# A change to a kernel

A Trainium2 kernel in Tile for eight cores. Each change is traced through the code before it is run; then its result is given, and at the end why.

## The inputs

From the reference program:

~~~python
kernel_name = 'mk_macaron_d1_jaxref_r8_043eac'
_drawn_inputs = setup_float32
def setup_float32(seed: int=0):
    np.random.seed(seed)
    _w = jnp.asarray
    def _L0_attn_setup():
        import jax, jax.numpy as jnp
        import numpy as np
        from jax import lax
        N_EMBD = 128
        N_HEAD = 16
        HEAD_DIM = N_EMBD // N_HEAD
        EPS = 1e-06
        B, T = (4, 256)
        def _feature_map(x):
            return jax.nn.elu(x) + 1.0
        key = jax.random.key(0)
        ks = jax.random.split(key, 5)
        scale = 1.0 / np.sqrt(N_EMBD)
        return {'x': jax.random.normal(ks[0], (B, T, N_EMBD), jnp.float32), 'W_attn': jax.random.normal(ks[1], (N_EMBD, 3 * N_EMBD), jnp.float32) * scale, 'b_attn': jax.random.normal(ks[2], (3 * N_EMBD,), jnp.float32) * 0.01, 'W_proj': jax.random.normal(ks[3], (N_EMBD, N_EMBD), jnp.float32) * scale, 'b_proj': jax.random.normal(ks[4], (N_EMBD,), jnp.float32) * 0.01}
    _L0_attn_in = _L0_attn_setup()
    def _L0_ffn_setup():
        import jax, jax.numpy as jnp
        import numpy as np
        B, S = (4, 64)
        H = 128
        I = 352
        E = 8
        K = 2
        IS = 176
        key = jax.random.key(0)
        ks = jax.random.split(key, 8)
        def init(k, shape, fan_in):
            return (jax.random.normal(k, shape, jnp.float32) / np.sqrt(fan_in)).astype(jnp.float32)
        return {'hidden_states': jax.random.normal(ks[0], (B, S, H), jnp.float32), 'gate_w': init(ks[1], (H, E), H), 'Wg': init(ks[2], (E, H, I), H), 'Wu': init(ks[3], (E, H, I), H), 'Wd': init(ks[4], (E, I, H), I), 'Sg': init(ks[5], (H, IS), H), 'Su': init(ks[6], (H, IS), H), 'Sd': init(ks[7], (IS, H), IS)}
    _L0_ffn_in = _L0_ffn_setup()
    _d = {'L0_attn_x': _L0_attn_in['x'], 'L0_attn_W_attn': _L0_attn_in['W_attn'], 'L0_attn_b_attn': _L0_attn_in['b_attn'], 'L0_attn_W_proj': _L0_attn_in['W_proj'], 'L0_attn_b_proj': _L0_attn_in['b_proj'], 'L0_ffn_gate_w': _L0_ffn_in['gate_w'], 'L0_ffn_Wg': _L0_ffn_in['Wg'], 'L0_ffn_Wu': _L0_ffn_in['Wu'], 'L0_ffn_Wd': _L0_ffn_in['Wd'], 'L0_ffn_Sg': _L0_ffn_in['Sg'], 'L0_ffn_Su': _L0_ffn_in['Su'], 'L0_ffn_Sd': _L0_ffn_in['Sd']}
    _x0 = _d['L0_attn_x']
    _d['L0_attn_x'] = jax.random.normal(jax.random.fold_in(jax.random.key(0), 1), (32, 256, 128), dtype=_x0.dtype)
    del _x0
    return _d
def setup_float32(seed=0):
    import zlib
    import numpy as np
    out = dict(_drawn_inputs(seed))
    spreads = {}
    factors = {'L0_attn_b_attn': 3.526, 'L0_attn_b_proj': 3.795}
    for name, (base, spread) in spreads.items():
        noise = np.random.default_rng([zlib.crc32(name.encode()), seed]).standard_normal(out[name].shape)
        drawn = base * np.exp(spread * noise) if base else spread * noise
        out[name] = jnp.asarray(drawn.astype(out[name].dtype))
    for name, factor in factors.items():
        out[name] = (out[name] * factor).astype(out[name].dtype)
    return out
def setup_inputs():
    return {k: jnp.asarray(v).astype(jnp.bfloat16) for k, v in setup_float32(0).items()}
~~~

## The kernel

This version passes the check below. Lines that stand in the diff are not repeated here, as marked.

~~~python
from concourse import bass, mybir
F32 = mybir.dt.float32
BF = mybir.dt.bfloat16
ALU = mybir.AluOpType
ACT = mybir.ActivationFunctionType
AX = mybir.AxisListType
def input_shard_spec():
    return {"L0_attn_x": (("core_a", "core_b", "hbm"), None, None)}
def kernel(tc, ins, outs):
    nc = tc.nc
    out = outs[0]
    x_d = ins["L0_attn_x"]
    E, H, I = ins["L0_ffn_Wg"].shape
    IS = ins["L0_ffn_Sg"].shape[1]
    NTOK = x_d.shape[0] * x_d.shape[1]
    NT = NTOK // 128
    NB = NT // 2
    EI = E * I
# ... lines 19 to 87 stand in the diff
        nc.vector.tensor_sub(out=gc[:], in0=gw[:], in1=pgw[:])
        gch = cst.tile([128, E], BF, name="gch")
        nc.vector.tensor_copy(out=gch[:], in_=gc[:])
        gcl = cst.tile([128, E], BF, name="gcl")
        nc.vector.tensor_sub(out=gcl[:], in0=gc[:], in1=gch[:])
        cross = {}
        for t in range(NR):
# ... lines 95 to 106 stand in the diff
            st = wk.tile([128, 2, 6], F32, name="st")
            mv = wk.tile([128, 2, 2], F32, name="mv")
            for i in range(2):
                nc.vector.bn_stats(out=st[:, i, :], in_=src[:, i, :])
            for i in range(2):
                nc.vector.bn_aggr(out=mv[:, i, :], in_=st[:, i, :])
            ve = wk.tile([128, 2], F32, name="ve")
            nc.gpsimd.tensor_scalar_add(out=ve[:], in0=mv[:, :, 1], scalar1=1e-5)
            rs = wk.tile([128, 2], F32, name="rs")
            nc.gpsimd.tensor_tensor(out=rs[:], in0=ve[:], in1=mhalf[:], op=ALU.pow)
            return mv, rs
        def apply_ln(eng, dst, src, mv, rs):
# ... lines 119 to 334 stand in the diff
~~~

## The check

Each version is built for the chip and then run in the instruction-level simulator with its race detector on. The run must end, and the outputs must be finite and agree with the reference within bounds. A version can fail by a data race, a semaphore race, a deadlock, NaN or inf, wrong values, a read of memory that it has not written, or a refusal by the build. The simulator fills memory that was never written with NaN and refuses most reads of bytes that still belong to an earlier tile. Tile gives a tile its slot at its first write; tiles of one tag take their slots in the order in which the code first writes them, while other ready work may be reordered; a deadlock over slots is found when the kernel is built.

## Change 1, to the kernel above

~~~diff
--- before.py
+++ after.py
@@ -19,69 +19,54 @@
     TOT = EI + IS
     NI = (TOT + 127) // 128
     NR = EI // 128
+    PAD = NI * 128
+    NS = NI // 2
     NH, HD = 16, 8
     from contextlib import ExitStack
     with ExitStack() as es:
         cst = es.enter_context(tc.tile_pool(name="cst", bufs=1))
-        wk = es.enter_context(tc.tile_pool(name="wk", bufs=3))
-        hp = es.enter_context(tc.tile_pool(name="hp", bufs=4))
+        wk = es.enter_context(tc.tile_pool(name="wk", bufs=2))
+        xp = es.enter_context(tc.tile_pool(name="xp", bufs=3))
+        hp = es.enter_context(tc.tile_pool(name="hp", bufs=6))
+        sgp = es.enter_context(tc.tile_pool(name="sgp", bufs=14))
         pg = es.enter_context(tc.tile_pool(name="pg", bufs=2, space=bass.MemoryType.PSUM))
         pu = es.enter_context(tc.tile_pool(name="pu", bufs=2, space=bass.MemoryType.PSUM))
         po = es.enter_context(tc.tile_pool(name="po", bufs=1, space=bass.MemoryType.PSUM))
         pm = es.enter_context(tc.tile_pool(name="pm", bufs=3, space=bass.MemoryType.PSUM))
+        dr = es.enter_context(tc.tile_pool(name="dr", bufs=3, space=bass.MemoryType.DRAM))
         xb = cst.tile([128, NT, 128], BF, name="xb")
-        dr = es.enter_context(tc.tile_pool(name="dr", bufs=3, space=bass.MemoryType.DRAM))
         xf = x_d[:, :, :].flatten_outer_dims().rearrange("(t p) h -> p t h", p=128)
-        nc.sync.dma_start(out=xb[:, 0:2, :], in_=xf[:, 0:2, :])
-        Wg = cst.tile([128, TOT], BF, name="Wg")
-        Wu = cst.tile([128, TOT], BF, name="Wu")
+        Wg = cst.tile([128, PAD], BF, name="Wg")
+        Wu = cst.tile([128, PAD], BF, name="Wu")
         Wd = cst.tile([128, NI, 128], BF, name="Wd")
         gw = cst.tile([128, E], BF, name="gw")
         Wa = cst.tile([128, 3 * H], BF, name="Wa")
         Wp = cst.tile([128, H], BF, name="Wp")
-        ba = cst.tile([2, 3 * H], BF, name="ba")
-        bp = cst.tile([1, H], BF, name="bp")
+        ba = cst.tile([128, 3 * H], BF, name="ba")
+        bp = cst.tile([128, H], BF, name="bp")
+        nc.sync.dma_start(out=xb[:, 0:2, :], in_=xf[:, 0:2, :])
+        nc.scalar.dma_start(out=gw[:], in_=ins["L0_ffn_gate_w"][:, :])
+        nc.sync.dma_start(out=xb[:, 2:NT, :], in_=xf[:, 2:NT, :])
         nc.scalar.dma_start(out=Wg[:, 0:EI].rearrange("h (e i) -> h e i", e=E),
                             in_=ins["L0_ffn_Wg"][:, :, :].rearrange("e h i -> h e i"))
-        nc.sync.dma_start(out=gw[:], in_=ins["L0_ffn_gate_w"][:, :])
-        nc.sync.dma_start(out=xb[:, 2:NT, :], in_=xf[:, 2:NT, :])
         nc.sync.dma_start(out=Wu[:, 0:EI].rearrange("h (e i) -> h e i", e=E),
                           in_=ins["L0_ffn_Wu"][:, :, :].rearrange("e h i -> h e i"))
-        nc.scalar.dma_start(out=Wd[:, 0:NR, :],
-                            in_=ins["L0_ffn_Wd"][:, :, :].flatten_outer_dims().rearrange("(t p) h -> p t h", p=128))
         nc.sync.dma_start(out=Wg[:, EI:TOT], in_=ins["L0_ffn_Sg"][:, :])
         nc.sync.dma_start(out=Wu[:, EI:TOT], in_=ins["L0_ffn_Su"][:, :])
-        nc.sync.dma_start(out=Wd[:, NR, :], in_=ins["L0_ffn_Sd"][0:128, :])
-        nc.sync.dma_start(out=Wd[0:IS - 128, NR + 1, :], in_=ins["L0_ffn_Sd"][128:IS, :])
-        nc.sync.dma_start(out=Wa[:], in_=ins["L0_attn_W_attn"][:, :])
-        nc.sync.dma_start(out=Wp[:], in_=ins["L0_attn_W_proj"][:, :])
-        nc.gpsimd.memset(ba[:], 1.0)
-        nc.sync.dma_start(out=ba[0:1, :], in_=ins["L0_attn_b_attn"][:].rearrange("(o f) -> o f", o=1))
-        nc.sync.dma_start(out=bp[:], in_=ins["L0_attn_b_proj"][:].rearrange("(o f) -> o f", o=1))
         ident = cst.tile([128, 128], BF, name="ident")
         nc.gpsimd.memset(ident[:], 1.0)
         nc.gpsimd.affine_select(out=ident[:], in_=ident[:], pattern=[[-1, 128]], compare_op=ALU.is_equal,
                                 fill=0.0, base=0, channel_multiplier=1)
         mhalf = cst.tile([128, 2], F32, name="mhalf")
         nc.gpsimd.memset(mhalf[:], -0.5)
-        tri = cst.tile([128, 128], BF, name="tri")
-        nc.gpsimd.memset(tri[:], 1.0)
-        nc.gpsimd.affine_select(out=tri[:], in_=tri[:], pattern=[[1, 128]], compare_op=ALU.is_ge,
-                                fill=0.0, base=0, channel_multiplier=-1)
-        bd = cst.tile([128, NH], F32, name="bd")
-        nc.gpsimd.memset(bd[:], 1.0)
-        nc.gpsimd.affine_select(out=bd[:], in_=bd[:], pattern=[[-HD, NH]], compare_op=ALU.is_ge,
-                                fill=0.0, base=0, channel_multiplier=1)
-        nc.gpsimd.affine_select(out=bd[:], in_=bd[:], pattern=[[HD, NH]], compare_op=ALU.is_ge,
-                                fill=0.0, base=HD - 1, channel_multiplier=-1)
-        jm = cst.tile([128, 4], F32, name="jm")
-        nc.vector.tensor_reduce(out=jm[:], in_=bd[:].rearrange("p (g j) -> p j g", j=4), op=ALU.add, axis=AX.X)
-        ones = cst.tile([2, 256], BF, name="ones")
-        nc.gpsimd.memset(ones[:], 1.0)
-        mone = cst.tile([128, 1], F32, name="mone")
-        nc.gpsimd.memset(mone[:], -1.0)
         jmat = cst.tile([128, 128], BF, name="jmat")
-        nc.gpsimd.memset(jmat[:], 1.0 / 128)
+        nc.vector.memset(jmat[:], 1.0 / 128)
+        warm = cst.tile([128, 1], F32, name="warm")
+        nc.scalar.activation(out=warm[:], in_=mhalf[:, 0:1], func=ACT.Silu)
+        NCP = 3
+        ccp = [cst.tile([128, 2, 128], BF, name=f"ccp{k}") for k in range(NCP)]
+        for k in range(NCP):
+            nc.vector.memset(ccp[k][:], 0.0)
         pgw = pm.tile([128, E], F32, name="pgw", tag="m")
         nc.tensor.matmul(pgw[:], jmat[:], gw[:], start=True, stop=True)
         gc = cst.tile([128, E], F32, name="gc")
@@ -95,12 +80,47 @@
             e0, e1 = (128 * t) // I, (128 * t + 127) // I
             if e0 != e1:
                 cross[t] = (e0, e1, e1 * I - 128 * t)
+        cidx = {t: k for k, t in enumerate(cross)}
         Wx = cst.tile([128, max(1, len(cross)), 2, 128], BF, name="Wx")
-        nc.gpsimd.memset(Wx[:], 0.0)
-        for k, (t, (e0, e1, sp)) in enumerate(cross.items()):
-            nc.gpsimd.tensor_copy(out=Wx[:, k, 0, 0:sp], in_=Wu[:, 128 * t:128 * t + sp])
-            nc.gpsimd.tensor_copy(out=Wx[:, k, 1, sp:128], in_=Wu[:, 128 * t + sp:128 * t + 128])
-        cidx = {t: k for k, t in enumerate(cross)}
+        bd = cst.tile([128, NH], F32, name="bd")
+        jm = cst.tile([128, 4], F32, name="jm")
+        tri = cst.tile([128, 128], BF, name="tri")
+        ones = cst.tile([128, 256], BF, name="ones")
+        mone = cst.tile([128, 1], F32, name="mone")
+        def late_setup():
+            nc.vector.memset(Wx[:], 0.0)
+            nc.vector.memset(Wg[:, TOT:PAD], 0.0)
+            nc.vector.memset(Wu[:, TOT:PAD], 0.0)
+            nc.vector.memset(Wd[:, NI - 1, :], 0.0)
+            nc.vector.memset(ba[:], 0.0)
+            nc.vector.memset(ba[32:33, 0:2 * H], 1.0)
+            nc.vector.memset(bp[:], 0.0)
+            nc.vector.memset(ones[:], 1.0)
+            nc.vector.memset(mone[:], -1.0)
+            nc.scalar.dma_start(out=Wd[:, 0:NR, :],
+                                in_=ins["L0_ffn_Wd"][:, :, :].flatten_outer_dims().rearrange("(t p) h -> p t h", p=128))
+            nc.sync.dma_start(out=Wd[:, NR, :], in_=ins["L0_ffn_Sd"][0:128, :])
+            nc.sync.dma_start(out=Wd[0:IS - 128, NR + 1, :], in_=ins["L0_ffn_Sd"][128:IS, :])
+            yield
+            for k, (t, (e0, e1, sp)) in enumerate(cross.items()):
+                nc.gpsimd.tensor_copy(out=Wx[:, k, 0, 0:sp], in_=Wu[:, 128 * t:128 * t + sp])
+                nc.gpsimd.tensor_copy(out=Wx[:, k, 1, sp:128], in_=Wu[:, 128 * t + sp:128 * t + 128])
+            yield
+            nc.sync.dma_start(out=Wa[:], in_=ins["L0_attn_W_attn"][:, :])
+            nc.sync.dma_start(out=Wp[:], in_=ins["L0_attn_W_proj"][:, :])
+            nc.sync.dma_start(out=ba[0:1, :], in_=ins["L0_attn_b_attn"][:].rearrange("(o f) -> o f", o=1))
+            nc.sync.dma_start(out=bp[0:1, :], in_=ins["L0_attn_b_proj"][:].rearrange("(o f) -> o f", o=1))
+            nc.gpsimd.memset(tri[:], 1.0)
+            nc.gpsimd.affine_select(out=tri[:], in_=tri[:], pattern=[[1, 128]], compare_op=ALU.is_ge,
+                                    fill=0.0, base=0, channel_multiplier=-1)
+            yield
+            nc.gpsimd.memset(bd[:], 1.0)
+            nc.gpsimd.affine_select(out=bd[:], in_=bd[:], pattern=[[-HD, NH]], compare_op=ALU.is_ge,
+                                    fill=0.0, base=0, channel_multiplier=1)
+            nc.gpsimd.affine_select(out=bd[:], in_=bd[:], pattern=[[HD, NH]], compare_op=ALU.is_ge,
+                                    fill=0.0, base=HD - 1, channel_multiplier=-1)
+            nc.vector.tensor_reduce(out=jm[:], in_=bd[:].rearrange("p (g j) -> p j g", j=4), op=ALU.add, axis=AX.X)
+        X0 = [xb[:, 2 * b:2 * b + 2, :] for b in range(NB)]
         X1 = [cst.tile([128, 2, 128], F32, name=f"x1_{b}") for b in range(NB)]
         X2 = [cst.tile([128, 2, 128], F32, name=f"x2_{b}") for b in range(NB)]
         def stats(src):
@@ -119,216 +139,270 @@
             for i in range(2):
                 eng.tensor_scalar(out=dst[:, i, :], in0=src[:, i, :], scalar1=mv[:, i, 0:1],
                                   scalar2=rs[:, i:i + 1], op0=ALU.subtract, op1=ALU.mult)
-        def prep(src, raw):
+        npre = [0]
+        def prep(src, raw, res, first=False):
             mv, rs = stats(src)
+            yield
             hi = wk.tile([128, 2, 128], BF, name="hi")
-            pt = pm.tile([128, 2, 256], BF, name="pt", tag="m")
-            xT = wk.tile([128, 2, 256], BF, name="xT")
-            pl = pm.tile([128, 2, E], F32, name="pl", tag="m")
+            xT = xp.tile([128, 2, 256], BF, name="xT")
             if raw:
+                pt = pm.tile([128, 2, 256], BF, name="pt", tag="m")
+                for i in range(2):
+                    nc.tensor.transpose(pt[:, 1, 128 * i:128 * i + 128], src[:, i, :], ident[:])
                 apply_ln(nc.vector, hi, src, mv, rs)
-                for i in range(2):
-                    nc.tensor.transpose(pt[:, 1, 128 * i:128 * i + 128], src[:, i, :], ident[:])
+                yield
                 for i in range(2):
                     nc.tensor.transpose(pt[:, 0, 128 * i:128 * i + 128], hi[:, i, :], ident[:])
                 nc.scalar.copy(out=xT[:], in_=pt[:])
+                res["xT"] = xT
+                yield
+                pl = pm.tile([128, 2, E], F32, name="pl", tag="m")
                 for i in range(2):
                     xs = xT[:, 1, 128 * i:128 * i + 128]
                     nc.tensor.matmul(pl[:, i, :], xs, gch[:], start=True, stop=False)
                     nc.tensor.matmul(pl[:, i, :], xs, gcl[:], start=False, stop=True)
             else:
                 xn = wk.tile([128, 2, 128], F32, name="xn")
-                apply_ln(nc.vector, xn, src, mv, rs)
+                apply_ln(nc.gpsimd, xn, src, mv, rs)
+                yield
                 nc.gpsimd.tensor_copy(out=hi[:], in_=xn[:])
                 lo = wk.tile([128, 2, 128], BF, name="lo")
                 nc.gpsimd.tensor_sub(out=lo[:], in0=xn[:], in1=hi[:])
+                yield
+                pt = pm.tile([128, 2, 256], BF, name="pt", tag="m")
                 for i in range(2):
                     nc.tensor.transpose(pt[:, 0, 128 * i:128 * i + 128], hi[:, i, :], ident[:])
                 for i in range(2):
                     nc.tensor.transpose(pt[:, 1, 128 * i:128 * i + 128], lo[:, i, :], ident[:])
                 nc.scalar.copy(out=xT[:], in_=pt[:])
+                res["xT"] = xT
+                yield
+                pl = pm.tile([128, 2, E], F32, name="pl", tag="m")
                 for i in range(2):
                     nc.tensor.matmul(pl[:, i, :], xT[:, 0, 128 * i:128 * i + 128], gw[:], start=True, stop=False)
                     nc.tensor.matmul(pl[:, i, :], xT[:, 1, 128 * i:128 * i + 128], gw[:], start=False, stop=True)
-            lg = wk.tile([128, 2, E], F32, name="lg")
-            if raw:
-                for i in range(2):
-                    nc.vector.tensor_scalar_mul(out=lg[:, i, :], in0=pl[:, i, :], scalar1=rs[:, i:i + 1])
-            else:
-                nc.vector.tensor_copy(out=lg[:], in_=pl[:])
             mx = wk.tile([128, 2, 8], F32, name="mx")
             for i in range(2):
-                nc.vector.max(out=mx[:, i, :], in_=lg[:, i, :])
+                nc.vector.max(out=mx[:, i, :], in_=pl[:, i, :])
             sm = wk.tile([128, 2, 1], F32, name="sm")
             nc.vector.tensor_add(out=sm[:], in0=mx[:, :, 0:1], in1=mx[:, :, 1:2])
             z = wk.tile([128, 2, E], F32, name="z")
-            nc.vector.scalar_tensor_tensor(out=z[:], in0=lg[:], scalar=2.0, in1=sm[:].to_broadcast([128, 2, E]),
-                                           op0=ALU.mult, op1=ALU.subtract)
+            nc.vector.scalar_tensor_tensor(out=z[:], in0=sm[:].to_broadcast([128, 2, E]), scalar=-0.5, in1=pl[:],
+                                           op0=ALU.mult, op1=ALU.add)
+            mk = wk.tile([128, 2, E], F32, name="mk")
+            nc.vector.tensor_tensor(out=mk[:], in0=pl[:], in1=mx[:, :, 1:2].to_broadcast([128, 2, E]), op=ALU.is_ge)
             th = wk.tile([128, 2, E], F32, name="th")
-            nc.scalar.activation(out=th[:], in_=z[:], func=ACT.Tanh, scale=0.5)
-            mk = wk.tile([128, 2, E], F32, name="mk")
-            nc.vector.tensor_tensor(out=mk[:], in0=lg[:], in1=mx[:, :, 1:2].to_broadcast([128, 2, E]), op=ALU.is_ge)
-            cc = wk.tile([128, 2, E], BF, name="cc")
-            nc.vector.scalar_tensor_tensor(out=cc[:], in0=th[:], scalar=1.0, in1=mk[:], op0=ALU.add, op1=ALU.mult)
-            pc = pm.tile([E, 256], BF, name="pc", tag="m")
+            if raw:
+                for i in range(2):
+                    nc.scalar.activation(out=th[:, i, :], in_=z[:, i, :], func=ACT.Tanh, scale=rs[:, i:i + 1])
+            else:
+                nc.scalar.activation(out=th[:], in_=z[:], func=ACT.Tanh)
+            yield
+            cc = ccp[npre[0] % NCP]
+            npre[0] += 1
+            nc.vector.scalar_tensor_tensor(out=cc[:, :, 0:E], in0=th[:], scalar=1.0, in1=mk[:], op0=ALU.add,
+                                           op1=ALU.mult)
+            yield
+            pc = pm.tile([128, 256], BF, name="pc", tag="m")
             for i in range(2):
                 nc.tensor.transpose(pc[:, 128 * i:128 * i + 128], cc[:, i, :], ident[:])
             cT = wk.tile([E, 256], BF, name="cT")
-            nc.scalar.mul(out=cT[:], in_=pc[:], mul=0.5)
+            nc.scalar.mul(out=cT[:], in_=pc[0:E, :], mul=0.5)
             cd = dr.tile([E, 256], BF, name="cd")
             nc.sync.dma_start(out=cd[:], in_=cT[:])
             cb = wk.tile([128, E, 256], BF, name="cb")
             nc.sync.dma_start(out=cb[:], in_=cd[:].partition_broadcast(128))
-            xc = wk.tile([128, E, 256], BF, name="xc")
-            for e0, e1, eng in ((0, 2, nc.vector), (2, 3, nc.gpsimd), (3, 4, nc.gpsimd), (4, 6, nc.vector),
-                                (6, 7, nc.gpsimd), (7, 8, nc.gpsimd)):
-                eng.tensor_tensor(out=xc[:, e0:e1, :], in0=cb[:, e0:e1, :],
-                                  in1=xT[:, 0:1, :].to_broadcast([128, e1 - e0, 256]), op=ALU.mult)
-            return xT, xc
-        def ffn(src, dst, pr):
-            xT, xc = pr
-            acc = po.tile([128, 2, 128], F32, name="acc")
-            for t0 in range(0, NI, 2):
-                g = pg.tile([128, 2, 256], F32, name="g")
-                u = pu.tile([128, 2, 256], F32, name="u")
-                rows = [min(128, TOT - 128 * (t0 + j)) for j in range(2)]
-                for j in range(2):
-                    t, r = t0 + j, rows[j]
-                    nc.tensor.matmul(g[0:r, j, :], Wg[:, 128 * t:128 * t + r], xT[:, 0, :], start=True, stop=True)
-                for j in range(2):
-                    t, r = t0 + j, rows[j]
-                    if t >= NR:
-                        nc.tensor.matmul(u[0:r, j, :], Wu[:, 128 * t:128 * t + r], xT[:, 0, :], start=True, stop=True)
-                    elif t in cross:
-                        e0, e1, sp = cross[t]
-                        nc.tensor.matmul(u[:, j, :], Wx[:, cidx[t], 0, :], xc[:, e0, :], start=True, stop=False)
-                        nc.tensor.matmul(u[:, j, :], Wx[:, cidx[t], 1, :], xc[:, e1, :], start=False, stop=True)
-                    else:
-                        nc.tensor.matmul(u[:, j, :], Wu[:, 128 * t:128 * t + 128], xc[:, (128 * t) // I, :],
-                                         start=True, stop=True)
-                sg = hp.tile([128, 2, 256], BF, name="sg")
-                hh = hp.tile([128, 2, 256], BF, name="hh")
-                if rows[0] == rows[1]:
-                    nc.scalar.activation(out=sg[:], in_=g[:], func=ACT.Silu)
-                    nc.vector.tensor_tensor(out=hh[:], in0=u[:], in1=sg[:], op=ALU.mult)
-                else:
-                    for j in range(2):
-                        r = rows[j]
-                        nc.scalar.activation(out=sg[0:r, j, :], in_=g[0:r, j, :], func=ACT.Silu)
-                        nc.vector.tensor_tensor(out=hh[0:r, j, :], in0=u[0:r, j, :], in1=sg[0:r, j, :], op=ALU.mult)
-                for j in range(2):
-                    t, r = t0 + j, rows[j]
-                    for i in range(2):
-                        nc.tensor.matmul(acc[:, i, :], hh[0:r, j, 128 * i:128 * i + 128], Wd[0:r, t, :],
-                                         start=(t == 0 and i == 0), stop=(t == NI - 1 and i == 1),
-                                         skip_group_check=True)
-            nc.vector.scalar_tensor_tensor(out=dst, in0=acc[:], scalar=0.5, in1=src, op0=ALU.mult, op1=ALU.add)
+            yield
+            xc = xp.tile([128, E, 256], BF, name="xc")
+            res["xc"] = xc
+            for e in range(E):
+                eng = nc.gpsimd
+                if first and e in (0, 1, 3, 5, 6):
+                    eng = nc.vector
+                eng.tensor_tensor(out=xc[:, e, :], in0=cb[:, e, :], in1=xT[:, 0, :], op=ALU.mult)
+                if e % 2 == 1:
+                    yield
         def attn(src, dst):
             mv, rs = stats(src)
+            yield
             hi = wk.tile([128, 2, 128], BF, name="hia")
-            apply_ln(nc.vector, hi, src, mv, rs)
+            apply_ln(nc.gpsimd, hi, src, mv, rs)
+            v1 = wk.tile([128, 2, NH, HD + 1], BF, name="v1")
+            nc.gpsimd.memset(v1[:, :, :, HD:HD + 1], 1.0)
+            yield
             pt = pm.tile([128, 256], BF, name="pta", tag="m")
             for i in range(2):
                 nc.tensor.transpose(pt[:, 128 * i:128 * i + 128], hi[:, i, :], ident[:])
             xT = wk.tile([128, 256], BF, name="xTa")
             nc.scalar.copy(out=xT[:], in_=pt[:])
+            yield
             pqk = pm.tile([128, 2, 256], F32, name="pqk", tag="m")
             for c in range(2):
                 nc.tensor.matmul(pqk[:, c, :], Wa[:, 128 * c:128 * c + 128], xT[:], start=True, stop=False)
                 nc.tensor.matmul(pqk[:, c, :], ba[:, 128 * c:128 * c + 128], ones[:], start=False, stop=True)
             ex = wk.tile([128, 2, 256], F32, name="ex")
             nc.scalar.activation(out=ex[:], in_=pqk[:], func=ACT.Exp, bias=mone[:])
+            yield
+            pv = pm.tile([128, 2, 128], F32, name="pv", tag="m")
+            for i in range(2):
+                nc.tensor.matmul(pv[:, i, :], xT[:, 128 * i:128 * i + 128], Wa[:, 256:384], start=True, stop=False)
+                nc.tensor.matmul(pv[:, i, :], ones[:, 0:128], ba[:, 256:384], start=False, stop=True)
             phi = wk.tile([128, 2, 256], BF, name="phi")
             nc.vector.scalar_tensor_tensor(out=phi[:], in0=ex[:], scalar=1.0, in1=pqk[:], op0=ALU.min, op1=ALU.max)
+            nc.scalar.copy(out=v1[:, :, :, 0:HD], in_=pv[:].rearrange("p i (h d) -> p i h d", h=NH))
+            yield
             qm = wk.tile([128, 4, 256], BF, name="qm")
             for j in range(4):
-                nc.gpsimd.tensor_scalar_mul(out=qm[:, j, :], in0=phi[:, 0, :], scalar1=jm[:, j:j + 1])
-            pv = pm.tile([128, 2, 128], F32, name="pv", tag="m")
-            for i in range(2):
-                nc.tensor.matmul(pv[:, i, :], xT[:, 128 * i:128 * i + 128], Wa[:, 256:384], start=True, stop=False)
-                nc.tensor.matmul(pv[:, i, :], ones[0:1, 0:128], ba[0:1, 256:384], start=False, stop=True)
-            v1 = wk.tile([128, 2, NH, HD + 1], BF, name="v1")
-            nc.gpsimd.memset(v1[:, :, :, HD:HD + 1], 1.0)
-            for i in range(2):
-                nc.scalar.copy(out=v1[:, i, :, 0:HD], in_=pv[:, i, :].rearrange("p (h d) -> p h d", h=NH))
+                nc.vector.tensor_scalar_mul(out=qm[:, j, :], in0=phi[:, 0, :], scalar1=jm[:, j:j + 1])
             pk = pm.tile([128, 128], BF, name="pk", tag="m")
             nc.tensor.transpose(pk[:], phi[:, 1, 0:128], ident[:])
             kt = wk.tile([128, 128], BF, name="kt")
             nc.scalar.copy(out=kt[:], in_=pk[:])
-            pkv = pm.tile([128, NH, HD + 1], F32, name="pkv", tag="m")
-            nc.tensor.matmul(pkv[:], kt[:], v1[:, 0, :, :], start=True, stop=True)
+            yield
+            yb = wk.tile([128, 2, 128], BF, name="yb")
             kv = wk.tile([128, NH, HD + 1], BF, name="kv")
-            nc.vector.tensor_tensor(out=kv[:], in0=pkv[:], in1=bd[:].to_broadcast([128, NH, HD + 1])
-                                    if False else bd[:].rearrange("p (h o) -> p h o", o=1).to_broadcast([128, NH, HD + 1]),
-                                    op=ALU.mult)
-            yb = wk.tile([128, 2, 128], BF, name="yb")
-            for i in range(2):
-                py = pm.tile([128, NH, HD + 1], F32, name="py", tag="m")
-                S = wk.tile([128, NH, 128], BF, name="S")
-                for q in range(4):
-                    ps = pm.tile([128, 4, 128], F32, name="ps", tag="m")
-                    nc.tensor.matmul(ps[:], phi[32 * q:32 * q + 32, 1, 128 * i:128 * i + 128],
-                                     qm[32 * q:32 * q + 32, :, 128 * i:128 * i + 128], start=True, stop=True)
-                    sl = S[:, 4 * q:4 * q + 4, :]
-                    if q % 2 == 0:
-                        nc.vector.tensor_tensor(out=sl, in0=ps[:],
-                                                in1=tri[:].rearrange("p (o t) -> p o t", o=1).to_broadcast([128, 4, 128]),
-                                                op=ALU.mult)
-                    else:
-                        nc.scalar.copy(out=sl, in_=ps[:])
-                        nc.gpsimd.affine_select(out=sl, in_=sl, pattern=[[0, 4], [1, 128]], compare_op=ALU.is_ge,
-                                                fill=0.0, base=0, channel_multiplier=-1)
-                for h in range(NH):
-                    nc.tensor.matmul(py[:, h, :], S[:, h, :], v1[:, i, h, :], start=(h == 0), stop=(i == 0 and h == NH - 1),
-                                     skip_group_check=True)
-                if i == 1:
-                    nc.tensor.matmul(py[:], phi[:, 0, 128:256], kv[:], start=False, stop=True, skip_group_check=True)
+            def norm(py, i):
                 dn = wk.tile([128, NH, 1], F32, name="dn")
                 nc.vector.tensor_scalar_add(out=dn[:], in0=py[:, :, HD:HD + 1], scalar1=1e-6)
                 rd = wk.tile([128, NH, 1], F32, name="rd")
                 nc.vector.reciprocal(out=rd[:], in_=dn[:])
                 nc.vector.tensor_tensor(out=yb[:, i, :].rearrange("p (h d) -> p h d", h=NH), in0=py[:, :, 0:HD],
                                         in1=rd[:].to_broadcast([128, NH, HD]), op=ALU.mult)
+            for i in range(2):
+                S = wk.tile([128, NH, 128], BF, name="S")
+                for q0 in (0, 2):
+                    pss = []
+                    for q in (q0, q0 + 1):
+                        ps = pm.tile([128, 4, 128], F32, name="ps", tag="m")
+                        nc.tensor.matmul(ps[:], phi[32 * q:32 * q + 32, 1, 128 * i:128 * i + 128],
+                                         qm[32 * q:32 * q + 32, :, 128 * i:128 * i + 128], start=True, stop=True)
+                        pss.append(ps)
+                    for q, ps in zip((q0, q0 + 1), pss):
+                        sl = S[:, 4 * q:4 * q + 4, :]
+                        if q % 2 == 0:
+                            nc.vector.tensor_tensor(out=sl, in0=ps[:],
+                                                    in1=tri[:].rearrange("p (o t) -> p o t", o=1).to_broadcast([128, 4, 128]),
+                                                    op=ALU.mult)
+                        else:
+                            nc.scalar.copy(out=sl, in_=ps[:])
+                            nc.gpsimd.affine_select(out=sl, in_=sl, pattern=[[0, 4], [1, 128]], compare_op=ALU.is_ge,
+                                                    fill=0.0, base=0, channel_multiplier=-1)
+                    yield
+                    if i == 0 and q0 == 0:
+                        pkv = pm.tile([128, NH, HD + 1], F32, name="pkv", tag="m")
+                        nc.tensor.matmul(pkv[:], kt[:], v1[:, 0, :, :], start=True, stop=True)
+                        nc.vector.tensor_tensor(out=kv[:], in0=pkv[:],
+                                                in1=bd[:].rearrange("p (h o) -> p h o", o=1).to_broadcast([128, NH, HD + 1]),
+                                                op=ALU.mult)
+                        yield
+                yield
+                py = pm.tile([128, NH, HD + 1], F32, name="py", tag="m")
+                for h in range(NH):
+                    nc.tensor.matmul(py[:, h, :], S[:, h, :], v1[:, i, h, :], start=(h == 0), stop=(i == 0 and h == NH - 1),
+                                     skip_group_check=True)
+                if i == 1:
+                    nc.tensor.matmul(py[:], phi[:, 0, 128:256], kv[:], start=False, stop=True, skip_group_check=True)
+                norm(py, i)
+                yield
             pyT = pm.tile([128, 256], BF, name="pyT", tag="m")
             for i in range(2):
                 nc.tensor.transpose(pyT[:, 128 * i:128 * i + 128], yb[:, i, :], ident[:])
             yT = wk.tile([128, 256], BF, name="yT")
             nc.scalar.copy(out=yT[:], in_=pyT[:])
+            yield
             pp = pm.tile([128, 2, 128], F32, name="pp", tag="m")
             for i in range(2):
                 nc.tensor.matmul(pp[:, i, :], yT[:, 128 * i:128 * i + 128], Wp[:], start=True, stop=False)
-                nc.tensor.matmul(pp[:, i, :], ones[0:1, 0:128], bp[:], start=False, stop=True)
+                nc.tensor.matmul(pp[:, i, :], ones[:, 0:128], bp[:], start=False, stop=True)
             nc.vector.tensor_add(out=dst, in0=pp[:], in1=src)
         ob = [cst.tile([128, 2, 128], BF, name=f"ob{b}") for b in range(NB)]
         every = [cst.tile([128, 8, 2, 128], BF, name=f"ev{b}") for b in range(NB)]
         of = out[:, :, :].flatten_outer_dims().rearrange("(r t p) h -> p r t h", r=8, p=128)
-        X0 = [xb[:, 2 * b:2 * b + 2, :] for b in range(NB)]
+        R1 = [{} for _ in range(NB)]
+        R2 = [{} for _ in range(NB)]
         with tc.collective(replica_groups=[list(range(8))], shared_outs=[e[:] for e in every], sems=NB) as cc_:
-            def f2(b, pr):
-                ffn(X2[b][:], ob[b][:], pr)
+            def send(b):
                 cc_.remote_dma_broadcast_einops(every[b][:], ob[b][:], remote_sem=cc_.sems[b],
                                                 repeat="R p t f -> S p R t f")
                 cc_.wait_inc(cc_.sems[b], 16, acquire=[every[b][:]])
                 for i in range(2):
                     nc.sync.dma_start(out=of[:, :, 2 * b + i, :], in_=every[b][:, :, i, :])
-            p = {}
-            p[0] = prep(X0[0], True)
-            p[1] = prep(X0[1], True)
-            ffn(X0[0], X1[0][:], p[0])
-            p[2] = prep(X0[2], True)
-            attn(X1[0][:], X2[0][:])
-            ffn(X0[1], X1[1][:], p[1])
-            p[3] = prep(X0[3], True)
-            attn(X1[1][:], X2[1][:])
-            ffn(X0[2], X1[2][:], p[2])
-            p[4] = prep(X2[0], False)
-            attn(X1[2][:], X2[2][:])
-            ffn(X0[3], X1[3][:], p[3])
-            p[5] = prep(X2[1], False)
-            attn(X1[3][:], X2[3][:])
-            f2(0, p[4])
-            p[6] = prep(X2[2], False)
-            f2(1, p[5])
-            p[7] = prep(X2[3], False)
-            f2(2, p[6])
-            f2(3, p[7])
+            slots = [(1, 0), (1, 1), (1, 2), (2, 0), (1, 3), (2, 1), (2, 2), (2, 3)]
+            jobs = [
+                [late_setup(), 4, 0, 6],
+                [prep(X0[1], True, R1[1]), 10, 0, 9],
+                [prep(X0[2], True, R1[2]), 10, 10, 21],
+                [attn(X1[0][:], X2[0][:]), 16, 15, 27],
+                [prep(X2[0][:], False, R2[0]), 11, 27, 37],
+                [attn(X1[1][:], X2[1][:]), 16, 27, 42],
+                [prep(X0[3], True, R1[3]), 10, 36, 46],
+                [attn(X1[2][:], X2[2][:]), 16, 40, 54],
+                [prep(X2[1][:], False, R2[1]), 11, 47, 59],
+                [prep(X2[2][:], False, R2[2]), 11, 58, 70],
+                [attn(X1[3][:], X2[3][:]), 16, 63, 75],
+                [prep(X2[3][:], False, R2[3]), 11, 75, 83],
+            ]
+            done = [0] * len(jobs)
+            def side(s, upto=None):
+                for k, (gen, n, s0, s1) in enumerate(jobs):
+                    if s < s0:
+                        continue
+                    want = n if s >= s1 else (n * (s - s0 + 1)) // (s1 - s0 + 1)
+                    while done[k] < want:
+                        done[k] += 1
+                        next(gen, None)
+                    if s == s1:
+                        for _ in gen:
+                            pass
+            for _ in prep(X0[0], True, R1[0], first=True):
+                pass
+            NSTEP = NS * len(slots)
+            LAG = 2
+            pend = []
+            acc = [None]
+            def down(job):
+                s, hh = job
+                slot, p = divmod(s, NS)
+                lay, b = slots[slot]
+                if p == 0:
+                    acc[0] = po.tile([128, 2, 128], F32, name="acc")
+                a = acc[0]
+                for j in range(2):
+                    t = 2 * p + j
+                    for i in range(2):
+                        nc.tensor.matmul(a[:, i, :], hh[:, j, 128 * i:128 * i + 128], Wd[:, t, :],
+                                         start=(t == 0 and i == 0), stop=(t == NI - 1 and i == 1),
+                                         skip_group_check=True)
+                if p == NS - 1:
+                    src, dst = (X0[b], X1[b][:]) if lay == 1 else (X2[b][:], ob[b][:])
+                    nc.vector.scalar_tensor_tensor(out=dst, in0=a[:], scalar=0.5, in1=src, op0=ALU.mult, op1=ALU.add)
+                    if lay == 2:
+                        send(b)
+            for s in range(NSTEP + LAG):
+                if s < NSTEP:
+                    slot, p = divmod(s, NS)
+                    lay, b = slots[slot]
+                    r = (R1 if lay == 1 else R2)[b]
+                    xT, xc = r["xT"], r["xc"]
+                    g = pg.tile([128, 2, 256], F32, name="g")
+                    u = pu.tile([128, 2, 256], F32, name="u")
+                    for j in range(2):
+                        t = 2 * p + j
+                        nc.tensor.matmul(g[:, j, :], Wg[:, 128 * t:128 * t + 128], xT[:, 0, :], start=True, stop=True)
+                    sg = sgp.tile([128, 2, 256], BF, name="sg")
+                    nc.scalar.activation(out=sg[:], in_=g[:], func=ACT.Silu)
+                    for j in range(2):
+                        t = 2 * p + j
+                        if t in cross:
+                            e0, e1, sp = cross[t]
+                            nc.tensor.matmul(u[:, j, :], Wx[:, cidx[t], 0, :], xc[:, e0, :], start=True, stop=False)
+                            nc.tensor.matmul(u[:, j, :], Wx[:, cidx[t], 1, :], xc[:, e1, :], start=False, stop=True)
+                        else:
+                            rhs = xT[:, 0, :] if t >= NR else xc[:, (128 * t) // I, :]
+                            nc.tensor.matmul(u[:, j, :], Wu[:, 128 * t:128 * t + 128], rhs, start=True, stop=True)
+                    hh = hp.tile([128, 2, 256], BF, name="hh")
+                    nc.vector.tensor_tensor(out=hh[:], in0=u[:], in1=sg[:], op=ALU.mult)
+                    pend.append((s, hh))
+                    side(s)
+                if s >= LAG:
+                    down(pend.pop(0))
~~~

### Trace

1. Hunks in order.
 - Pools and constants: `PAD`, `NS` added; `wk` 3→2 bufs, new `xp` 3, `hp` 6, `sgp` 14; PSUM pools unchanged. `Wg`/`Wu` widen to `PAD`; `ba`, `bp`, `ones` grow to 128 partitions. DMAs are reordered and some leave for later. `warm` and three `ccp` tiles are new.
 - Setup: `Wx`, `bd`, `jm`, `tri`, `ones` and `mone` are declared, and the writes of them move into the generator `late_setup()`.
 - `prep` and `attn` become generators; logits are read straight from PSUM `pl`; `cc` is padded to 128 columns.
 - `ffn` disappears; a step loop of `NSTEP` steps does gate/up matmuls, `side(s)` advances the generators, `down` lags by 2.

2. Constants. E=8, I=352, IS=176, so EI=2816, TOT=2992, NI=24, NR=22, PAD=3072, NS=12. Each core holds 4×256=1024 tokens, so NT=8, NB=4. Slots are 8, NSTEP=96.

3. Space. The `cst` pool: `xb` 2 KiB, `Wg`+`Wu` 12, `Wd` 6, `Wx` 3, `X1`+`X2` 8, `ob` 2, `every` 16, rest a few KiB. `wk` at two buffers is about 50 KiB, `xp` 15, `hp` 6, `sgp` 14. That is roughly 125 KiB, far below the 208 KiB the Trainium skill's SBUF page gives as usable. PSUM is 2+2+1+3 = 8 banks, and `g` is 2×256×4 = 2 KiB, one bank.

4. Bias rows. Does the wider `ba` still add q+1 and k+1? `nc.vector.memset(ba[32:33, 0:2 * H], 1.0)` puts one row of ones on columns 0..255 only, row 0 gets the bias by DMA, the rest is 0. Summing 128 partitions against `ones` gives bias+1 for q and k, bias alone for v. `bp` has only row 0 nonzero. The values are as before.

5. Gate arithmetic. Old: lg = pl·rs, tanh(0.5(2lg − sm)). New: z = pl − 0.5·sm, tanh with `scale=rs[:, i:i + 1]`. With rs positive the two are equal, and the comparison with the second maximum does not change under a positive scale. Each VectorE instruction here has at most one PSUM tensor input, `pl`; `sm` and `mx` are in SBUF. Legal.

6. `cc` padding. `ccp[k]` is zeroed before use, columns 0:8 are written, `pc` is [128, 256] and `pc[0:E, :]` is read. Reuse every third prep comes one yield after the write, and at most two preps overlap there. Closed.

7. Schedule of data between generators. `X1[0]` is written by `down` of step 11, run at s=13; `attn` on it starts at s=15. `X1[1]` lands at s=25, its `attn` begins at 27; `X1[2]` at 37 against 40; `X1[3]` at 61 against 63. `attn(X1[0])` drains at 27, before `prep(X2[0])` in the same `side(27)` because of list order; the same holds for batch 3 at 75.

8. Slot 3 begins at s=36 while `prep(X2[0])` ends at 37. Is `r["xc"]` there, and written? Through s=35 the count is 11·9//11 = 9 pieces; piece 8 sets `res["xc"]` and writes experts 0,1, piece 9 experts 2,3. Step 36 reads expert 0; `side(36)` adds experts 4,5 and `side(37)` 6,7. Step p=1 reads experts 0 and 1. The writes come ahead of the reads.

9. Now the moved writes of constants: who writes `Wx` before its first read? The only writes are in `late_setup()`: piece 1 has `nc.vector.memset(Wx[:], 0.0)`, piece 2 the `nc.gpsimd.tensor_copy(out=Wx[:, k, 0, 0:sp], ...)` pair. Its job is `[late_setup(), 4, 0, 6]`. The pace in `side`: `(n * (s - s0 + 1)) // (s1 - s0 + 1)`.
 - s=0: 4·1//7 = 0. No piece runs.
 - s=1: 4·2//7 = 1. Piece 1 runs.
 - s=2: 12//7 = 1. s=3: 16//7 = 2, piece 2 runs. s=5: 3. s=6: all, drained.
 No other call advances this generator before the loop; the only thing run there is `for _ in prep(X0[0], True, R1[0], first=True)`.

10. The first read of `Wx`. `cross` holds tiles where `(128*t)//I` differs from `(128*t+127)//I`. For t=2: 256//352 = 0 and 383//352 = 1, so t=2 is a member, sp = 352−256 = 96. The others are t=5, 8, 13, 16, 19. In the step loop s=1 gives p=1, t=2 and 3. For t=2 the branch `if t in cross` issues `nc.tensor.matmul(u[:, j, :], Wx[:, cidx[t], 0, :], xc[:, e0, :], ...)`. This stands above `side(s)` in the loop body.

11. Could the read be tied to the later write anyway? Program order is: step 0 matmuls, `side(0)` with zero pieces, step 1 matmuls including the `Wx` read, then `side(1)` with the memset. Dependencies are tracked from accesses in the order traced, so the memset is a write after that read, not its producer. At the matmul, `Wx` has no write at all, and the 96 useful columns copied from `Wu` come only in `side(3)`. At s=2, t=5 also reads `Wx` after the memset but before the copies, so even past step 1 those values would be zero rather than weights.

12. Remaining late constants, briefly. `Wd` is first read by `down` at s=2; its DMA is traced in `side(1)`, so it is ordered. The padding of `Wg`, `Wu` is read at p=11, well after. `Wa`, `tri`, `bd`, `jm`, `mone` are complete by s=6 and first read by `attn` from s=15. Only `Wx` is late.

13. PSUM tag `m`, 3 slots: could a cycle form? Raw `pt` and `pqk` each live across one yield, and the `ps` pair takes two. Their finishing readers (`xT` copy, `phi`) do not need the later tile, so waiting tiles get slots. No cycle appears in the printed order, though all interleavings of the `wk` tags were not run out.

14. Weighing. The space, arithmetic and cross-generator order hold. The read of `Wx[:, 0, 0, :]` at s=1 precedes every write to that tile on every schedule, since it is fixed by the integer division giving 0 at s=0 and by `side(s)` standing after the matmuls. It is met ahead of the zero-weight fault at s=2. Here a read of `Wx` with no write behind it is a read of memory never written. The forecast is that the version fails on this unwritten read.

Verdict before the run: it reads memory that it has not written, or goes out of bounds (chance of passing: 3 in 100).

### Result

The version read memory that it had not written, or went out of bounds.

~~~text
concourse.bass_interp.WorkerFailure: Worker process crashed during simulation: 1 (exit code 1), 2 (exit code 1), 3 (exit code 1), 4 (exit code 1), 5 (exit code 1), 6 (exit code 1), 7 (exit code 1), 8 (exit code 1)
Worker 1 raised RuntimeError: Attempt to read data for sbuf tensor Wx_162 (id: 25) accessed memory that's uninitialized
(The other workers' errors are in this exception's `raised`, and on stderr.)
~~~

## Trying a fix

Steps 9 to 11 found it: `Wx_162`, named by all-core Worker 1's error, is `Wx`, read at s=1 before any write. Both writing pieces must be traced in `side(0)` at the latest. Ending the job's window at 1 gives 4·1//2 = 2 there, keeping `late_setup()` whole.

~~~diff
--- before.py
+++ after.py
@@ -330,5 +330,5 @@
             slots = [(1, 0), (1, 1), (1, 2), (2, 0), (1, 3), (2, 1), (2, 2), (2, 3)]
             jobs = [
-                [late_setup(), 4, 0, 6],
+                [late_setup(), 4, 0, 1],
                 [prep(X0[1], True, R1[1]), 10, 0, 9],
                 [prep(X0[2], True, R1[2]), 10, 10, 21],
~~~

With two pieces in `side(0)`, the memset and all six pairs of copies precede the `Wx` matmul of step 1; `side(1)` drains the rest, ahead of every reader. No tile is added, so space stands at roughly 125 KiB. The early pieces use no PSUM slot. The remaining risk is a fault hidden so far in the interleaved generators, such as a wrong value; their counts and windows look sound. Chance of passing: 88 in 100.

The patched version passed the check.

The pass confirms that `Wx` was read too early, and shows no second fault; the patched version was not run on a chip. The patch cures the order itself, with both writing pieces traced in `side(0)`. It gives up part of the change's spreading of setup: four pieces now end at s=1, not s=6. Running the first two pieces before the step loop would be another place to mend it.

## Why change 1 failed

A read depends only on writes traced before it; the rule comes from the code and from tile tracking. In the starting kernel the memset and copies were straight-line setup ahead of every FFN.

On a chip, where it was not run, the results would be wrong too: leftover SBUF bytes would enter t=2, and t=5 would lose its up values, for batch 0 on every core.

The trace in hindsight. The forecast was right, by the true cause. Steps 9 to 11 decided it, and their piece counts recount correctly.

Step 3 is wrong in one number: it says `wk` is "about 50 KiB". Its tags add up to 19,512 bytes, so two buffers take 39,024 bytes, about 38 KiB before padding. The space verdict is unaffected.

Step 6 misstates one thing. What comes one yield after the write of `ccp[k]` is its read by the transposes; its reuse comes three preps later. The conclusion of that step holds.

Step 13 left the `wk` interleavings open. The patched version has the same pools, and its pass closes the deadlock doubt for its own order. The second fault named in step 11, zeros at t=5, is absent from that version.

To carry over. When setup writes move into a generator paced by integer division, list for each tile the step at which its writing piece runs and the step of its first read. Note too whether the advance call stands before or after that read in the loop body.
